# Uneven layer-1 blocks with a swapped-operand 32-sample tail, layer-1 bias folded into the weights, and one-hot work split into thirds in the schedule

A Trainium2 kernel in raw Bass, reviewed for correctness before it was run.

## The reference

~~~python
import numpy as np
import jax
import jax.numpy as jnp
def _softmax(x, axis=-1):
    return jax.nn.softmax(x, axis=axis)
def _gelu(x):
    return jax.nn.gelu(x, approximate=True)
def _silu(x):
    return jax.nn.silu(x)
def _sigmoid(x):
    return jax.nn.sigmoid(x)
def _layernorm(x, axis=-1, eps=1e-05):
    m = jnp.mean(x, axis=axis, keepdims=True)
    v = jnp.var(x, axis=axis, keepdims=True)
    return (x - m) / jnp.sqrt(v + eps)
def _scatter_add(tgt, idx, src, axis=0):
    return tgt.at[idx].add(src)
def _segment_sum(src, seg, n):
    return jax.ops.segment_sum(src, seg, n)
kernel_name = 'mk_dlrm_tower_d1_rec_r8_6732dc'
def setup_inputs(seed: int=0):
    np.random.seed(seed)
    _w = jnp.asarray
    def _rec_inputs():
        import jax
        import jax.numpy as jnp
        _tk = jax.random.key(seed)
        ids = jnp.stack([jax.random.randint(jax.random.fold_in(_tk, 200 + f), (512,), 0, v, jnp.int32) for f, v in enumerate([1250, 1250, 1250, 12500, 125000, 1000, 1000, 1000, 1250, 12500, 1250, 1250, 1000, 1250, 1000, 1250, 1000, 1250, 1250, 12500, 1250, 1000, 1250, 1250, 1250, 1250])], axis=1)
        tbl_0 = 0.05 * jax.random.normal(jax.random.fold_in(_tk, 500 + 0), (1250, 128), jnp.float32)
        tbl_1 = 0.05 * jax.random.normal(jax.random.fold_in(_tk, 500 + 1), (1250, 128), jnp.float32)
        tbl_2 = 0.05 * jax.random.normal(jax.random.fold_in(_tk, 500 + 2), (1250, 128), jnp.float32)
        tbl_3 = 0.05 * jax.random.normal(jax.random.fold_in(_tk, 500 + 3), (12500, 128), jnp.float32)
        tbl_4 = 0.05 * jax.random.normal(jax.random.fold_in(_tk, 500 + 4), (125000, 128), jnp.float32)
        tbl_5 = 0.05 * jax.random.normal(jax.random.fold_in(_tk, 500 + 5), (1000, 128), jnp.float32)
        tbl_6 = 0.05 * jax.random.normal(jax.random.fold_in(_tk, 500 + 6), (1000, 128), jnp.float32)
        tbl_7 = 0.05 * jax.random.normal(jax.random.fold_in(_tk, 500 + 7), (1000, 128), jnp.float32)
        tbl_8 = 0.05 * jax.random.normal(jax.random.fold_in(_tk, 500 + 8), (1250, 128), jnp.float32)
        tbl_9 = 0.05 * jax.random.normal(jax.random.fold_in(_tk, 500 + 9), (12500, 128), jnp.float32)
        tbl_10 = 0.05 * jax.random.normal(jax.random.fold_in(_tk, 500 + 10), (1250, 128), jnp.float32)
        tbl_11 = 0.05 * jax.random.normal(jax.random.fold_in(_tk, 500 + 11), (1250, 128), jnp.float32)
        tbl_12 = 0.05 * jax.random.normal(jax.random.fold_in(_tk, 500 + 12), (1000, 128), jnp.float32)
        tbl_13 = 0.05 * jax.random.normal(jax.random.fold_in(_tk, 500 + 13), (1250, 128), jnp.float32)
        tbl_14 = 0.05 * jax.random.normal(jax.random.fold_in(_tk, 500 + 14), (1000, 128), jnp.float32)
        tbl_15 = 0.05 * jax.random.normal(jax.random.fold_in(_tk, 500 + 15), (1250, 128), jnp.float32)
        tbl_16 = 0.05 * jax.random.normal(jax.random.fold_in(_tk, 500 + 16), (1000, 128), jnp.float32)
        tbl_17 = 0.05 * jax.random.normal(jax.random.fold_in(_tk, 500 + 17), (1250, 128), jnp.float32)
        tbl_18 = 0.05 * jax.random.normal(jax.random.fold_in(_tk, 500 + 18), (1250, 128), jnp.float32)
        tbl_19 = 0.05 * jax.random.normal(jax.random.fold_in(_tk, 500 + 19), (12500, 128), jnp.float32)
        tbl_20 = 0.05 * jax.random.normal(jax.random.fold_in(_tk, 500 + 20), (1250, 128), jnp.float32)
        tbl_21 = 0.05 * jax.random.normal(jax.random.fold_in(_tk, 500 + 21), (1000, 128), jnp.float32)
        tbl_22 = 0.05 * jax.random.normal(jax.random.fold_in(_tk, 500 + 22), (1250, 128), jnp.float32)
        tbl_23 = 0.05 * jax.random.normal(jax.random.fold_in(_tk, 500 + 23), (1250, 128), jnp.float32)
        tbl_24 = 0.05 * jax.random.normal(jax.random.fold_in(_tk, 500 + 24), (1250, 128), jnp.float32)
        tbl_25 = 0.05 * jax.random.normal(jax.random.fold_in(_tk, 500 + 25), (1250, 128), jnp.float32)
        _rk = jax.random.fold_in(_tk, 7)
        r_dense_x = -0.000514642 + 1.00011 * jax.random.normal(jax.random.fold_in(_rk, 101), (512, 128), jnp.float32)
        W_top1 = 0.0456912 * jax.random.normal(jax.random.fold_in(_tk, 801), (479, 512), jnp.float32)
        W_top2 = 0.0441942 * jax.random.normal(jax.random.fold_in(_tk, 802), (512, 256), jnp.float32)
        W_top3 = 0.0625 * jax.random.normal(jax.random.fold_in(_tk, 803), (256, 1), jnp.float32)
        b_top1 = jnp.zeros((512,), jnp.float32)
        b_top2 = jnp.zeros((256,), jnp.float32)
        return (r_dense_x, ids, tbl_0, tbl_1, tbl_2, tbl_3, tbl_4, tbl_5, tbl_6, tbl_7, tbl_8, tbl_9, tbl_10, tbl_11, tbl_12, tbl_13, tbl_14, tbl_15, tbl_16, tbl_17, tbl_18, tbl_19, tbl_20, tbl_21, tbl_22, tbl_23, tbl_24, tbl_25, W_top1, b_top1, W_top2, b_top2, W_top3)
    r_dense_x, ids, tbl_0, tbl_1, tbl_2, tbl_3, tbl_4, tbl_5, tbl_6, tbl_7, tbl_8, tbl_9, tbl_10, tbl_11, tbl_12, tbl_13, tbl_14, tbl_15, tbl_16, tbl_17, tbl_18, tbl_19, tbl_20, tbl_21, tbl_22, tbl_23, tbl_24, tbl_25, W_top1, b_top1, W_top2, b_top2, W_top3 = _rec_inputs()
    def _L0_rec_setup():
        import jax, jax.numpy as jnp
        import numpy as np
        F = 26
        D = 128
        B = 2048
        _TRIU_I, _TRIU_J = np.triu_indices(F + 1, k=1)
        _TRIU_I = jnp.asarray(_TRIU_I)
        _TRIU_J = jnp.asarray(_TRIU_J)
        key = jax.random.key(seed)
        k1, k2 = jax.random.split(key)
        sparse_x = jax.random.normal(k1, (B, F, D), dtype=jnp.float32)
        dense_x = jax.random.normal(k2, (B, D), dtype=jnp.float32)
        return {'sparse_x': sparse_x, 'dense_x': dense_x}
    _L0_rec_all = _L0_rec_setup()
    _L0_rec_in = {k: v for k, v in _L0_rec_all.items() if k in ()}
    del _L0_rec_all
    return {'r_dense_x': r_dense_x, 'ids': ids, 'tbl_0': tbl_0, 'tbl_1': tbl_1, 'tbl_2': tbl_2, 'tbl_3': tbl_3, 'tbl_4': tbl_4, 'tbl_5': tbl_5, 'tbl_6': tbl_6, 'tbl_7': tbl_7, 'tbl_8': tbl_8, 'tbl_9': tbl_9, 'tbl_10': tbl_10, 'tbl_11': tbl_11, 'tbl_12': tbl_12, 'tbl_13': tbl_13, 'tbl_14': tbl_14, 'tbl_15': tbl_15, 'tbl_16': tbl_16, 'tbl_17': tbl_17, 'tbl_18': tbl_18, 'tbl_19': tbl_19, 'tbl_20': tbl_20, 'tbl_21': tbl_21, 'tbl_22': tbl_22, 'tbl_23': tbl_23, 'tbl_24': tbl_24, 'tbl_25': tbl_25, 'W_top1': W_top1, 'b_top1': b_top1, 'W_top2': W_top2, 'b_top2': b_top2, 'W_top3': W_top3}
def reference(r_dense_x, ids, tbl_0, tbl_1, tbl_2, tbl_3, tbl_4, tbl_5, tbl_6, tbl_7, tbl_8, tbl_9, tbl_10, tbl_11, tbl_12, tbl_13, tbl_14, tbl_15, tbl_16, tbl_17, tbl_18, tbl_19, tbl_20, tbl_21, tbl_22, tbl_23, tbl_24, tbl_25, W_top1, b_top1, W_top2, b_top2, W_top3):
    import jax
    import jax.numpy as jnp
    def _L0_rec_ref(sparse_x, dense_x):
        import jax, jax.numpy as jnp
        import numpy as np
        F = 26
        D = 128
        B = 2048
        _TRIU_I, _TRIU_J = np.triu_indices(F + 1, k=1)
        _TRIU_I = jnp.asarray(_TRIU_I)
        _TRIU_J = jnp.asarray(_TRIU_J)
        combined = jnp.concatenate([sparse_x, dense_x[:, None, :]], axis=1)
        interact = jnp.einsum('bfd,bgd->bfg', combined, combined)
        return interact[:, _TRIU_I, _TRIU_J]
    e = jnp.stack([tbl_0[ids[:, 0]], tbl_1[ids[:, 1]], tbl_2[ids[:, 2]], tbl_3[ids[:, 3]], tbl_4[ids[:, 4]], tbl_5[ids[:, 5]], tbl_6[ids[:, 6]], tbl_7[ids[:, 7]], tbl_8[ids[:, 8]], tbl_9[ids[:, 9]], tbl_10[ids[:, 10]], tbl_11[ids[:, 11]], tbl_12[ids[:, 12]], tbl_13[ids[:, 13]], tbl_14[ids[:, 14]], tbl_15[ids[:, 15]], tbl_16[ids[:, 16]], tbl_17[ids[:, 17]], tbl_18[ids[:, 18]], tbl_19[ids[:, 19]], tbl_20[ids[:, 20]], tbl_21[ids[:, 21]], tbl_22[ids[:, 22]], tbl_23[ids[:, 23]], tbl_24[ids[:, 24]], tbl_25[ids[:, 25]]], axis=1)
    z = _L0_rec_ref(e, r_dense_x)
    z = z.reshape(z.shape[0], -1)
    h = jnp.concatenate([z, r_dense_x], axis=1)
    h = jnp.maximum(h @ W_top1 + b_top1, 0.0)
    h = jnp.maximum(h @ W_top2 + b_top2, 0.0)
    y = h @ W_top3
    return y
_drawn_inputs = setup_inputs
def setup_inputs(seed=0):
    import zlib
    import numpy as np
    out = dict(_drawn_inputs(seed))
    spreads = {'b_top1': (0.0, 0.1), 'b_top2': (0.0, 0.1)}
    factors = {}
    for name, (base, spread) in spreads.items():
        noise = np.random.default_rng([zlib.crc32(name.encode()), seed]).standard_normal(out[name].shape)
        drawn = base * np.exp(spread * noise) if base else spread * noise
        out[name] = jnp.asarray(drawn.astype(out[name].dtype))
    for name, factor in factors.items():
        out[name] = (out[name] * factor).astype(out[name].dtype)
    return out
~~~

## The kernel before

This version passed the check below.

~~~python
import numpy as np
from contextlib import ExitStack
import concourse.bass as bass
from concourse import mybir
F32 = mybir.dt.float32
BF16 = mybir.dt.bfloat16
I32 = mybir.dt.int32
I16 = mybir.dt.int16
ALU = mybir.AluOpType
ACT = mybir.ActivationFunctionType
P = 128
B = 512
D = 128
FEATURES = 26
ROWS = [1250, 1250, 1250, 12500, 125000, 1000, 1000, 1000, 1250, 12500, 1250, 1250, 1000,
        1250, 1000, 1250, 1000, 1250, 1250, 12500, 1250, 1000, 1250, 1250, 1250, 1250]
ONEHOT = [5, 6, 7, 12, 14]
GATHERED = [f for f in range(FEATURES) if f not in ONEHOT]
NG, NH = len(GATHERED), len(ONEHOT)
SLOTS = NG + NH + 1
SLOT_FEATURE = GATHERED + ONEHOT + [FEATURES]
PAD = 32
VH = 1000
HC = 8
HP = VH // HC
PARTS = 3
SG = P // NG
NGATHER = -(-B // SG)
STEP_SAMPLES = 2 * SG
STEPS = -(-B // STEP_SAMPLES)
GROUP = 4
PAIR = 2
UNITS = -(-STEPS // 2)
CQ = 7
XROWS = PAD - SLOTS
H1, H2 = 512, 256
C1, C2 = H1 // P, H2 // P
BN = 128
BLOCKS = B // BN
G_RING = 12
G_SEMS = 8
T_RING = 2
Z_RING = 3
WARM = 12
H_RING = 2
def gather_samples(g):
    return min(SG, B - g * SG)
def step_samples(k):
    return min(STEP_SAMPLES, B - k * STEP_SAMPLES)
def step_gathers(k):
    return [g for g in (2 * k, 2 * k + 1) if g < NGATHER]
def block_units(n):
    return -(-(n + 1) * BN // (2 * STEP_SAMPLES))
def columns(j):
    return min(CQ, SLOTS - j * CQ)
def tower(nc, table, gather_ids, gather_rows, hot_tables, hot_ids, x_t, x_rows, w1, b1, w2, b2, w3, out):
    with ExitStack() as ctx:
        def sb(name, shape, dt):
            return ctx.enter_context(nc.sbuf_tensor(name, shape, dt))
        def pb(name, shape, dt):
            return ctx.enter_context(nc.psum_tensor(name, shape, dt))
        def sem(name):
            return ctx.enter_context(nc.semaphore(name))
        ids_raw = sb("ids_raw", [SG * NG, NGATHER], I32)
        ids_rows = sb("ids_rows", [SG * NG, 2], F32)
        ids_clamped = sb("ids_clamped", [SG * NG, NGATHER], I32)
        row_ids = sb("row_ids", [SG * NG, NGATHER], I32)
        gathered = sb("gathered", [SG * NG, G_RING * 2, D], F32)
        identity = sb("identity", [P, P], F32)
        blank = sb("blank", [P, 512], BF16)
        hot_raw = sb("hot_raw", [HP, NH, B], I32)
        hot_clamped = sb("hot_clamped", [HP, NH, B], I16)
        chunk_row_i = sb("chunk_row_i", [HP, HC], I32)
        chunk_row = sb("chunk_row", [HP, HC], F32)
        tab = sb("tab", [HP, NH, HC * D], F32)
        part = sb("part", [HP, NH, PARTS, HC * D], BF16)
        mask = sb("mask", [HP, H_RING, HC, B], BF16)
        x_sb = sb("x_sb", [D, B], F32)
        emb = sb("emb", [D, B, PAD], F32)
        z = sb("z", [P, CQ, B], F32)
        w1_sb = sb("w1_sb", [P, CQ, H1], F32)
        w2_sb = sb("w2_sb", [P, C1, H2], F32)
        w3_sb = sb("w3_sb", [P, C2], F32)
        b1_sb = sb("b1_sb", [P, C1], F32)
        b2_sb = sb("b2_sb", [P, C2], F32)
        h1 = sb("h1", [P, C1, BN], F32)
        h2 = sb("h2", [P, C2, BN], F32)
        y = sb("y", [1, B], F32)
        p_t = pb("p_t", [P, T_RING, 512], F32)
        p_z = pb("p_z", [P, Z_RING, 512], F32)
        p_1 = pb("p_1", [P, 2, 512], F32)
        p_2 = pb("p_2", [P, 512], F32)
        ids_in = sem("ids_in")
        hot_ids_in = [sem(f"hot_ids_in{e}") for e in range(NH)]
        tab_in = [sem(f"tab_in{e}") for e in range(NH)]
        tab_half_in = sem("tab_half_in")
        x_in = sem("x_in")
        dense_in = sem("dense_in")
        blank_ready = sem("blank_ready")
        iota_done = sem("iota_done")
        zeroed = sem("zeroed")
        identity_ready = sem("identity_ready")
        ids_step = sem("ids_step")
        ids_ready = sem("ids_ready")
        gather_in = [sem(f"gather_in{i}") for i in range(G_SEMS)]
        chunk_row_ready = sem("chunk_row_ready")
        hot_ids_ready = sem("hot_ids_ready")
        mask_ready = sem("mask_ready")
        high_ready = sem("high_ready")
        rest_ready = sem("rest_ready")
        mid_ready = sem("mid_ready")
        low_ready = sem("low_ready")
        hot_done = sem("hot_done")
        hot_copied = sem("hot_copied")
        pad_ready = sem("pad_ready")
        x_copied = sem("x_copied")
        t_done = sem("t_done")
        t_copied = sem("t_copied")
        inter_done = sem("inter_done")
        z_low_copied = sem("z_low_copied")
        z_high_copied = sem("z_high_copied")
        z_pad_ready = sem("z_pad_ready")
        l1_done = sem("l1_done")
        h1_ready = sem("h1_ready")
        l2_done = sem("l2_done")
        h2_ready = sem("h2_ready")
        l3_done = sem("l3_done")
        y_ready = sem("y_ready")
        out_done = sem("out_done")
        N_DENSE = 9
        def copy_interactions(copy, u, quadrants, signal):
            steps = [k for k in (2 * u, 2 * u + 1) if k < STEPS]
            count = sum(step_samples(k) for k in steps) // GROUP
            first = 2 * u * STEP_SAMPLES
            for s in quadrants:
                src = p_z[32 * s:32 * s + SLOTS, u % Z_RING, 0:count * PAIR * SLOTS].rearrange("p (g c) -> p g c", g=count)
                for j in range(4):
                    dst = z[32 * j:32 * j + SLOTS, 0:columns(j), first:first + count * GROUP]
                    dst = dst.rearrange("p t (g s) -> p g t s", s=GROUP)
                    c = (s % PAIR) * SLOTS + j * CQ
                    last = copy(dst[:, :, :, s], src[:, :, c:c + columns(j)])
            last.then_inc(signal, 1)
        def half(h):
            return slice(h * HC * D // 2, (h + 1) * HC * D // 2)
        block = ctx.enter_context(nc.Block())
        @block.sync
        def _(sp):
            sp.dma_start(ids_raw[:], gather_ids).then_inc(ids_in, 16)
            sp.dma_start(hot_raw[:, 0, :], hot_ids[:, 0, :]).then_inc(hot_ids_in[0], 16)
            sp.dma_start(tab[:, 0, half(1)], hot_tables[0][:, half(1)]).then_inc(tab_half_in, 16)
            for e in range(1, NH):
                sp.dma_start(hot_raw[:, e, :], hot_ids[:, e, :]).then_inc(hot_ids_in[e], 16)
                sp.dma_start(tab[:, e, :], hot_tables[e]).then_inc(tab_in[e], 16)
            sp.dma_start(x_sb[:], x_t).then_inc(x_in, 16)
            sp.wait_ge(t_done, 5)
            for j in range(4):
                n = columns(j)
                sp.dma_start(z[32 * j + SLOTS:32 * j + PAD, 0:n, :], x_rows[j, :, 0:n, :]).then_inc(dense_in, 16)
            sp.dma_start(w1_sb[:], w1).then_inc(dense_in, 16)
            sp.dma_start(w2_sb[:], w2).then_inc(dense_in, 16)
            sp.dma_start(w3_sb[:], w3).then_inc(dense_in, 16)
            sp.dma_start(b1_sb[:], b1).then_inc(dense_in, 16)
            sp.dma_start(b2_sb[:], b2).then_inc(dense_in, 16)
            sp.wait_ge(y_ready, BLOCKS)
            sp.dma_start(out, y[:]).then_inc(out_done, 16)
            sp.wait_ge(out_done, 16)
        @block.gpsimd
        def _(pool):
            nc.gpsimd.iota(chunk_row_i[:], [[1, HC]], base=0, channel_multiplier=HC).then_inc(iota_done, 1)
            nc.gpsimd.memset(identity[:], 0.0).then_inc(zeroed, 1)
            pool.wait_ge(zeroed, 1)
            nc.gpsimd.affine_select(out=identity[:], in_=identity[:], compare_op=ALU.not_equal, fill=1.0,
                                    base=0, pattern=[[-1, P]], channel_multiplier=1).then_inc(identity_ready, 1)
            pool.wait_ge(ids_ready, 1)
            for k in range(STEPS):
                if k >= G_SEMS:
                    pool.wait_ge(gather_in[k % G_SEMS], 32 * (k // G_SEMS))
                if k >= G_RING:
                    pool.wait_ge(t_done, k - G_RING + 1)
                for g in step_gathers(k):
                    rows = gather_samples(g) * NG
                    nc.gpsimd.indirect_dma_start(
                        gathered[0:rows, g % (2 * G_RING), :], None, table,
                        bass.IndirectOffsetOnAxis(row_ids[0:rows, g:g + 1], 0)).then_inc(gather_in[k % G_SEMS], 16)
        @block.vector
        def _(dve):
            nc.vector.memset(blank[:], 0.0).then_inc(blank_ready, 1)
            dve.wait_ge(ids_in, 32)
            nc.vector.tensor_scalar(ids_clamped[:], ids_raw[:], 0.0, ids_rows[:, 0:1], ALU.max, ALU.min).then_inc(ids_step, 1)
            dve.wait_ge(ids_step, 1)
            nc.vector.tensor_scalar(row_ids[:], ids_clamped[:], ids_rows[:, 1:2], None, ALU.add).then_inc(ids_ready, 1)
            dve.wait_ge(iota_done, 1)
            nc.vector.tensor_copy(chunk_row[:], chunk_row_i[:]).then_inc(chunk_row_ready, 1)
            dve.wait_ge(chunk_row_ready, 1)
            def make_mask(e):
                dve.wait_ge(hot_ids_in[e], 16)
                nc.vector.tensor_scalar(hot_clamped[:, e, :], hot_raw[:, e, :], 0, VH - 1, ALU.max, ALU.min).then_inc(hot_ids_ready, 1)
                dve.wait_ge(hot_ids_ready, e + 1)
                if e >= H_RING:
                    dve.wait_ge(hot_done, e - H_RING + 1)
                for c in range(HC):
                    nc.vector.tensor_scalar(mask[:, e % H_RING, c, :], hot_clamped[:, e, :], chunk_row[:, c:c + 1],
                                            None, ALU.is_equal).then_inc(mask_ready, 1)
            def make_rest(e):
                for h in range(2):
                    dve.wait_ge(high_ready, 2 * e + h + 1)
                    nc.vector.tensor_tensor(tab[:, e, half(h)], tab[:, e, half(h)], part[:, e, 0, half(h)],
                                            ALU.subtract).then_inc(rest_ready, 1)
            def make_low(e):
                for h in range(2):
                    dve.wait_ge(mid_ready, 2 * e + h + 1)
                    nc.vector.tensor_tensor(part[:, e, 2, half(h)], tab[:, e, half(h)], part[:, e, 1, half(h)],
                                            ALU.subtract).then_inc(low_ready, 1)
            make_mask(0)
            make_rest(0)
            make_low(0)
            make_mask(1)
            for e in range(1, NH):
                make_rest(e)
                if e + 1 < NH:
                    make_mask(e + 1)
                make_low(e)
            nc.vector.memset(z[96:128, CQ - 1, :], 0.0).then_inc(z_pad_ready, 1)
            nc.vector.memset(emb[:, :, SLOTS:PAD], 0.0).then_inc(pad_ready, 1)
            def layer1_out(n, bank):
                if n >= 1:
                    dve.wait_ge(l2_done, n)
                dve.wait_ge(l1_done, 2 * n + bank + 1)
                for c in (2 * bank, 2 * bank + 1):
                    at = c % 2 * BN
                    last = nc.vector.tensor_scalar(h1[0:64, c, 0:BN], p_1[0:64, c // 2, at:at + BN],
                                                   b1_sb[0:64, c:c + 1], 0.0, ALU.add, ALU.max)
                last.then_inc(h1_ready, 1)
            dve.wait_ge(dense_in, 16 * N_DENSE)
            for what, i in ORDER:
                if what == "interact" and (i % 2 == 1 or i == STEPS - 1):
                    dve.wait_ge(inter_done, i // 2 + 1)
                    copy_interactions(nc.vector.tensor_copy, i // 2, (0, 1), z_low_copied)
                if what == "layer1" and i % 2 == 1:
                    layer1_out(i // C1, i % C1 // 2)
        @block.scalar
        def _(act):
            act.dma_start(ids_rows[:], gather_rows).then_inc(ids_in, 16)
            act.dma_start(tab[:, 0, half(0)], hot_tables[0][:, half(0)]).then_inc(tab_in[0], 16)
            def cut_high(e):
                act.wait_ge(tab_in[e], 16)
                for h in range(2):
                    if e == 0 and h == 1:
                        act.wait_ge(tab_half_in, 16)
                    nc.scalar.copy(part[:, e, 0, half(h)], tab[:, e, half(h)]).then_inc(high_ready, 1)
            def cut_mid(e):
                for h in range(2):
                    act.wait_ge(rest_ready, 2 * e + h + 1)
                    nc.scalar.copy(part[:, e, 1, half(h)], tab[:, e, half(h)]).then_inc(mid_ready, 1)
            def copy_hot(e):
                act.wait_ge(hot_done, e + 1)
                nc.scalar.copy(emb[:, :, NG + e], p_1[:, e % 2, :]).then_inc(hot_copied, 1)
            def copy_t(k):
                act.wait_ge(t_done, k + 1)
                n = step_samples(k)
                first = k * STEP_SAMPLES
                nc.scalar.copy(emb[:, first:first + n, 0:NG],
                               p_t[:, k % T_RING, 0:n * NG].rearrange("p (n f) -> p n f", f=NG)).then_inc(t_copied, 1)
            def layer1_out(n, bank):
                if n >= 1:
                    act.wait_ge(l2_done, n)
                act.wait_ge(l1_done, 2 * n + bank + 1)
                for c in (2 * bank, 2 * bank + 1):
                    at = c % 2 * BN
                    last = nc.scalar.activation(h1[64:128, c, 0:BN], p_1[64:128, c // 2, at:at + BN],
                                                ACT.Relu, bias=b1_sb[64:128, c:c + 1])
                last.then_inc(h1_ready, 1)
            def layer2_out(n):
                act.wait_ge(l2_done, n + 1)
                if n >= 1:
                    act.wait_ge(l3_done, n)
                for c in range(C2):
                    last = nc.scalar.activation(h2[:, c, 0:BN], p_2[:, c * BN:(c + 1) * BN],
                                                ACT.Relu, bias=b2_sb[:, c:c + 1])
                last.then_inc(h2_ready, 1)
            def layer3_out(n):
                act.wait_ge(l3_done, n + 1)
                nc.scalar.copy(y[:, n * BN:(n + 1) * BN], p_2[0:1, 0:BN]).then_inc(y_ready, 1)
            cut_high(0)
            cut_mid(0)
            cut_high(1)
            act.wait_ge(x_in, 16)
            nc.scalar.copy(emb[:, :, SLOTS - 1], x_sb[:]).then_inc(x_copied, 1)
            for what, i in transposes_first(ORDER):
                if what == "hot":
                    if i + 2 < NH:
                        cut_high(i + 2)
                    if i + 1 < NH:
                        cut_mid(i + 1)
                    copy_hot(i)
                if what == "transpose":
                    copy_t(i)
                if what == "interact" and (i % 2 == 1 or i == STEPS - 1):
                    if i == 1:
                        act.wait_ge(dense_in, 16 * N_DENSE)
                    u = i // 2
                    act.wait_ge(inter_done, u + 1)
                    copy_interactions(nc.scalar.copy, u, (2, 3), z_high_copied)
                if what == "layer1" and i % 2 == 1:
                    layer1_out(i // C1, i % C1 // 2)
                if what == "layer2":
                    layer2_out(i)
                if what == "layer3":
                    layer3_out(i)
        @block.tensor
        def _(pe):
            def one_hot(e):
                if e >= 2:
                    pe.wait_ge(hot_copied, e - 1)
                for i, ready in enumerate((high_ready, mid_ready, low_ready)):
                    for c in range(HC):
                        if c % (HC // 2) == 0:
                            pe.wait_ge(ready, 2 * e + c // (HC // 2) + 1)
                        if i == 0:
                            pe.wait_ge(mask_ready, e * HC + c + 1)
                        last = nc.tensor.matmul(p_1[:, e % 2, :], part[:, e, i, c * D:(c + 1) * D], mask[:, e % H_RING, c, :],
                                                start=(i == 0 and c == 0), stop=(i == PARTS - 1 and c == HC - 1))
                last.then_inc(hot_done, 1)
            def transpose(k):
                if k == 0:
                    pe.wait_ge(identity_ready, 1)
                pe.wait_ge(gather_in[k % G_SEMS], 16 * len(step_gathers(k)) + 32 * (k // G_SEMS))
                if k >= T_RING:
                    pe.wait_ge(t_copied, k - T_RING + 1)
                at = 0
                for g in step_gathers(k):
                    rows = gather_samples(g) * NG
                    last = nc.tensor.transpose(p_t[:, k % T_RING, at:at + rows], gathered[0:rows, g % (2 * G_RING), :],
                                               identity[0:rows, 0:rows])
                    at += rows
                last.then_inc(t_done, 1)
            def interact(k):
                if k == 0:
                    pe.wait_ge(hot_copied, NH)
                    pe.wait_ge(pad_ready, 1)
                    pe.wait_ge(x_copied, 1)
                u = k // 2
                if k % 2 == 0 and u >= Z_RING:
                    pe.wait_ge(z_low_copied, u - Z_RING + 1)
                    pe.wait_ge(z_high_copied, u - Z_RING + 1)
                pe.wait_ge(t_copied, k + 1)
                w = PAIR * SLOTS
                for g in range(step_samples(k) // GROUP):
                    at = (k % 2 * (STEP_SAMPLES // GROUP) + g) * w
                    for half in range(2):
                        first = k * STEP_SAMPLES + g * GROUP + half * PAIR
                        last = nc.tensor.matmul(p_z[64 * half:64 * half + 64, u % Z_RING, at:at + w],
                                                emb[:, first:first + PAIR, :], emb[:, first:first + PAIR, 0:SLOTS],
                                                start=True, stop=True)
                if k % 2 == 1 or k == STEPS - 1:
                    last.then_inc(inter_done, 1)
            def layer1(n, c):
                if c == 0:
                    pe.wait_ge(z_low_copied, block_units(n))
                    pe.wait_ge(z_high_copied, block_units(n))
                if n == 0 and c == 0:
                    pe.wait_ge(dense_in, 16 * N_DENSE)
                    pe.wait_ge(z_pad_ready, 1)
                if n >= 1 and c % 2 == 0:
                    pe.wait_ge(h1_ready, 4 * n - 2 + c)
                at = c % 2 * BN
                for t in range(CQ):
                    last = nc.tensor.matmul(p_1[:, c // 2, at:at + BN], w1_sb[:, t, c * P:(c + 1) * P],
                                            z[:, t, n * BN:(n + 1) * BN], start=(t == 0), stop=(t == CQ - 1))
                if c % 2 == 1:
                    last.then_inc(l1_done, 1)
            def layer2(n):
                pe.wait_ge(h1_ready, 4 * (n + 1))
                if n >= 1:
                    pe.wait_ge(y_ready, n)
                for m in range(C2):
                    for c in range(C1):
                        last = nc.tensor.matmul(p_2[:, m * BN:(m + 1) * BN], w2_sb[:, c, m * P:(m + 1) * P],
                                                h1[:, c, 0:BN], start=(c == 0), stop=(c == C1 - 1))
                last.then_inc(l2_done, 1)
            def layer3(n):
                pe.wait_ge(h2_ready, n + 1)
                for c in range(C2):
                    last = nc.tensor.matmul(p_2[0:1, 0:BN], w3_sb[:, c:c + 1], h2[:, c, 0:BN],
                                            start=(c == 0), stop=(c == C2 - 1))
                last.then_inc(l3_done, 1)
            pe.wait_ge(blank_ready, 1)
            for i in range(WARM):
                nc.tensor.matmul(p_2[:], blank[:, 0:P], blank[:], start=True, stop=True)
            for what, i in ORDER:
                if what == "hot":
                    one_hot(i)
                if what == "transpose":
                    transpose(i)
                if what == "interact":
                    interact(i)
                if what == "layer1":
                    layer1(i // C1, i % C1)
                if what == "layer2":
                    layer2(i)
                if what == "layer3":
                    layer3(i)
def order():
    now = START
    done = {}
    todo = []
    next_of = dict.fromkeys(TIMES, 0)
    last = {"transpose": STEPS, "interact": STEPS, "hot": NH, "layer1": BLOCKS * C1, "layer2": BLOCKS, "layer3": BLOCKS}
    def at(what, i):
        never = float("inf")
        if what == "transpose":
            return GATHER_START + GATHER_STEP * (i + 1)
        if what == "hot":
            return START
        if what == "interact":
            return max(done.get(("transpose", min(i + 1, STEPS - 1)), never), done.get(("hot", NH - 1), never) + COPY,
                       done.get(("transpose", i), never) + COPY)
        if what == "layer1":
            return done.get(("interact", min(2 * block_units(i // C1), STEPS) - 1), never) + 2 * COPY
        if what == "layer2":
            return done.get(("layer1", C1 * i + C1 - 1), never) + 2 * COPY
        return done.get(("layer2", i), never) + 2 * COPY
    while any(next_of[w] < last[w] for w in last):
        open_work = [(w, next_of[w]) for w in TIMES if next_of[w] < last[w]]
        ready = [x for x in open_work if at(*x) <= now]
        if not ready:
            now = min(at(*x) for x in open_work)
            continue
        what, i = ready[0]
        now += TIMES[what]
        done[what, i] = now
        next_of[what] += 1
        todo.append((what, i))
    return todo
def transposes_first(todo):
    todo = list(todo)
    for n in range(len(todo) - 1):
        if todo[n][0] == "interact" and todo[n + 1][0] == "transpose" and todo[n + 1][1] < STEPS - 1:
            todo[n], todo[n + 1] = todo[n + 1], todo[n]
    return todo
START, GATHER_START, GATHER_STEP, COPY = 6.5, 6.4, 2.08, 0.6
TIMES = {"transpose": 0.22, "interact": 0.48, "layer3": 0.5, "layer2": 1.8, "layer1": 1.5, "hot": 5.2}
ORDER = order()
def kernel(**inputs):
    import concourse.bacc as bacc
    from concourse.bass_utils import run_bass_kernel_spmd as run
    a = {name: np.asarray(v) for name, v in inputs.items()}
    ids = a["ids"]
    table = np.concatenate([a[f"tbl_{f}"] for f in GATHERED])
    padded = np.zeros((NGATHER * SG, NG), ids.dtype)
    padded[:B] = ids[:, GATHERED]
    gather_ids = padded.reshape(NGATHER, SG * NG).T
    rows = [ROWS[f] for f in GATHERED]
    first = [sum(rows[:i]) for i in range(NG)]
    gather_rows = np.array([[r - 1, s] for r, s in zip(rows, first)] * SG, np.float32)
    hot_tables = np.stack([a[f"tbl_{f}"].reshape(HP, HC * D) for f in ONEHOT])
    hot_ids = ids[:, ONEHOT].T
    x = a["r_dense_x"]
    w1 = np.zeros((4, PAD, CQ, H1), np.float32)
    x_rows = np.zeros((4, XROWS, CQ, B), np.float32)
    pair = {}
    for i in range(FEATURES + 1):
        for j in range(i + 1, FEATURES + 1):
            pair[i, j] = len(pair)
    for q in range(1, SLOTS):
        for p in range(q):
            w1[q // CQ, p, q % CQ] = a["W_top1"][pair[tuple(sorted((SLOT_FEATURE[p], SLOT_FEATURE[q])))]]
    for d in range(D):
        c, r = divmod(d, XROWS)
        w1[c // CQ, SLOTS + r, c % CQ] = a["W_top1"][len(pair) + d]
        x_rows[c // CQ, r, c % CQ] = x[:, d]
    arrays = {
        "table": table,
        "gather_ids": gather_ids,
        "gather_rows": gather_rows,
        "hot_tables": hot_tables,
        "hot_ids": hot_ids.reshape(1, NH * B),
        "x_t": x.T,
        "x_rows": x_rows,
        "w1": w1.reshape(P, CQ, H1),
        "b1": a["b_top1"].reshape(C1, P).T,
        "w2": a["W_top2"].reshape(C1, P, H2).transpose(1, 0, 2),
        "b2": a["b_top2"].reshape(C2, P).T,
        "w3": a["W_top3"].reshape(C2, P).T,
    }
    arrays = {f"in_{name}": np.ascontiguousarray(v) for name, v in arrays.items()}
    nc = bacc.Bacc("TRN2", target_bir_lowering=False, num_devices=1)
    args = {name[3:]: nc.dram_tensor(name, v.shape, mybir.dt.from_np(v.dtype), kind="ExternalInput").ap()
            for name, v in arrays.items()}
    args["hot_ids"] = args["hot_ids"].rearrange("o (e b) -> (o e) b", e=NH).partition_broadcast(HP)
    out = nc.dram_tensor("out_y", (1, B), F32, kind="ExternalOutput").ap()
    tower(nc, out=out, **args)
    result = run(nc, [arrays], core_ids=[0]).results[0]["out_y"]
    return result.reshape(B, 1)
~~~

## The change

The batch is cut into blocks of 192, 160, 128 and 32 samples, so that little work is left once the last gathers arrive. The last 32 samples run layer 1 with operands swapped: four 32-partition column tiles, one per chunk of hidden units, share one bank, and one transpose brings the result back to hidden-on-partition form. The layer-1 bias becomes one more weight row against a row of ones, so each bank leaves PSUM in a single relu per engine. The one-hot matmuls are issued in three pieces per table, so gathered transposes can slip between them.

~~~diff
--- before.py
+++ after.py
@@ -34,10 +34,12 @@
 CQ = 7
 XROWS = PAD - SLOTS
 H1, H2 = 512, 256
 C1, C2 = H1 // P, H2 // P
-BN = 128
-BLOCKS = B // BN
+BLOCK_AT = [0, 192, 352, 480, B]
+BLOCKS = len(BLOCK_AT) - 1
+BN = 192
+TAIL = B - BLOCK_AT[-2]
 G_RING = 12
 G_SEMS = 8
 T_RING = 2
 Z_RING = 3
@@ -48,13 +50,15 @@
 def step_samples(k):
     return min(STEP_SAMPLES, B - k * STEP_SAMPLES)
 def step_gathers(k):
     return [g for g in (2 * k, 2 * k + 1) if g < NGATHER]
+def block_samples(n):
+    return BLOCK_AT[n + 1] - BLOCK_AT[n]
 def block_units(n):
-    return -(-(n + 1) * BN // (2 * STEP_SAMPLES))
+    return -(-BLOCK_AT[n + 1] // (2 * STEP_SAMPLES))
 def columns(j):
     return min(CQ, SLOTS - j * CQ)
-def tower(nc, table, gather_ids, gather_rows, hot_tables, hot_ids, x_t, x_rows, w1, b1, w2, b2, w3, out):
+def tower(nc, table, gather_ids, gather_rows, hot_tables, hot_ids, x_t, x_rows, w1, w2, b2, w3, out):
     with ExitStack() as ctx:
         def sb(name, shape, dt):
             return ctx.enter_context(nc.sbuf_tensor(name, shape, dt))
         def pb(name, shape, dt):
@@ -80,11 +84,11 @@
         z = sb("z", [P, CQ, B], F32)
         w1_sb = sb("w1_sb", [P, CQ, H1], F32)
         w2_sb = sb("w2_sb", [P, C1, H2], F32)
         w3_sb = sb("w3_sb", [P, C2], F32)
-        b1_sb = sb("b1_sb", [P, C1], F32)
         b2_sb = sb("b2_sb", [P, C2], F32)
         h1 = sb("h1", [P, C1, BN], F32)
+        tail_rows = sb("tail_rows", [P, P], F32)
         h2 = sb("h2", [P, C2, BN], F32)
         y = sb("y", [1, B], F32)
         p_t = pb("p_t", [P, T_RING, 512], F32)
         p_z = pb("p_z", [P, Z_RING, 512], F32)
@@ -120,15 +124,18 @@
         z_low_copied = sem("z_low_copied")
         z_high_copied = sem("z_high_copied")
         z_pad_ready = sem("z_pad_ready")
         l1_done = sem("l1_done")
+        tail_done = sem("tail_done")
+        tail_rows_ready = sem("tail_rows_ready")
+        tail_turned = sem("tail_turned")
         h1_ready = sem("h1_ready")
         l2_done = sem("l2_done")
         h2_ready = sem("h2_ready")
         l3_done = sem("l3_done")
         y_ready = sem("y_ready")
         out_done = sem("out_done")
-        N_DENSE = 9
+        N_DENSE = 8
         def copy_interactions(copy, u, quadrants, signal):
             steps = [k for k in (2 * u, 2 * u + 1) if k < STEPS]
             count = sum(step_samples(k) for k in steps) // GROUP
             first = 2 * u * STEP_SAMPLES
@@ -158,9 +165,8 @@
                 sp.dma_start(z[32 * j + SLOTS:32 * j + PAD, 0:n, :], x_rows[j, :, 0:n, :]).then_inc(dense_in, 16)
             sp.dma_start(w1_sb[:], w1).then_inc(dense_in, 16)
             sp.dma_start(w2_sb[:], w2).then_inc(dense_in, 16)
             sp.dma_start(w3_sb[:], w3).then_inc(dense_in, 16)
-            sp.dma_start(b1_sb[:], b1).then_inc(dense_in, 16)
             sp.dma_start(b2_sb[:], b2).then_inc(dense_in, 16)
             sp.wait_ge(y_ready, BLOCKS)
             sp.dma_start(out, y[:]).then_inc(out_done, 16)
             sp.wait_ge(out_done, 16)
@@ -225,20 +231,27 @@
             def layer1_out(n, bank):
                 if n >= 1:
                     dve.wait_ge(l2_done, n)
                 dve.wait_ge(l1_done, 2 * n + bank + 1)
-                for c in (2 * bank, 2 * bank + 1):
-                    at = c % 2 * BN
-                    last = nc.vector.tensor_scalar(h1[0:64, c, 0:BN], p_1[0:64, c // 2, at:at + BN],
-                                                   b1_sb[0:64, c:c + 1], 0.0, ALU.add, ALU.max)
-                last.then_inc(h1_ready, 1)
-            dve.wait_ge(dense_in, 16 * N_DENSE)
+                size = block_samples(n)
+                nc.vector.tensor_scalar(h1[0:64, 2 * bank:2 * bank + 2, 0:size],
+                                        p_1[0:64, bank, 0:2 * BN].rearrange("p (c n) -> p c n", c=2)[:, :, 0:size],
+                                        0.0, None, ALU.max).then_inc(h1_ready, 1)
+            def tail_out():
+                dve.wait_ge(tail_done, 1)
+                nc.vector.tensor_scalar(tail_rows[:], p_1[:, 0, 0:P], 0.0, None, ALU.max).then_inc(tail_rows_ready, 1)
+                dve.wait_ge(tail_turned, 1)
+                dve.wait_ge(l2_done, BLOCKS - 1)
+                nc.vector.tensor_copy(h1[0:64, :, 0:TAIL],
+                                      p_1[0:64, 1, 0:P].rearrange("p (c n) -> p c n", c=C1)[:, :, 0:TAIL]).then_inc(h1_ready, 1)
             for what, i in ORDER:
                 if what == "interact" and (i % 2 == 1 or i == STEPS - 1):
                     dve.wait_ge(inter_done, i // 2 + 1)
                     copy_interactions(nc.vector.tensor_copy, i // 2, (0, 1), z_low_copied)
                 if what == "layer1" and i % 2 == 1:
                     layer1_out(i // C1, i % C1 // 2)
+                if what == "tail":
+                    tail_out()
         @block.scalar
         def _(act):
             act.dma_start(ids_rows[:], gather_rows).then_inc(ids_in, 16)
             act.dma_start(tab[:, 0, half(0)], hot_tables[0][:, half(0)]).then_inc(tab_in[0], 16)
@@ -264,36 +277,44 @@
             def layer1_out(n, bank):
                 if n >= 1:
                     act.wait_ge(l2_done, n)
                 act.wait_ge(l1_done, 2 * n + bank + 1)
-                for c in (2 * bank, 2 * bank + 1):
-                    at = c % 2 * BN
-                    last = nc.scalar.activation(h1[64:128, c, 0:BN], p_1[64:128, c // 2, at:at + BN],
-                                                ACT.Relu, bias=b1_sb[64:128, c:c + 1])
-                last.then_inc(h1_ready, 1)
+                size = block_samples(n)
+                nc.scalar.activation(h1[64:128, 2 * bank:2 * bank + 2, 0:size],
+                                     p_1[64:128, bank, 0:2 * BN].rearrange("p (c n) -> p c n", c=2)[:, :, 0:size],
+                                     ACT.Relu).then_inc(h1_ready, 1)
+            def tail_out():
+                act.wait_ge(tail_turned, 1)
+                act.wait_ge(l2_done, BLOCKS - 1)
+                nc.scalar.copy(h1[64:128, :, 0:TAIL],
+                               p_1[64:128, 1, 0:P].rearrange("p (c n) -> p c n", c=C1)[:, :, 0:TAIL]).then_inc(h1_ready, 1)
             def layer2_out(n):
                 act.wait_ge(l2_done, n + 1)
                 if n >= 1:
                     act.wait_ge(l3_done, n)
+                size = block_samples(n)
                 for c in range(C2):
-                    last = nc.scalar.activation(h2[:, c, 0:BN], p_2[:, c * BN:(c + 1) * BN],
+                    last = nc.scalar.activation(h2[:, c, 0:size], p_2[:, c * BN:c * BN + size],
                                                 ACT.Relu, bias=b2_sb[:, c:c + 1])
                 last.then_inc(h2_ready, 1)
             def layer3_out(n):
                 act.wait_ge(l3_done, n + 1)
-                nc.scalar.copy(y[:, n * BN:(n + 1) * BN], p_2[0:1, 0:BN]).then_inc(y_ready, 1)
+                size = block_samples(n)
+                nc.scalar.copy(y[:, BLOCK_AT[n]:BLOCK_AT[n + 1]], p_2[0:1, 0:size]).then_inc(y_ready, 1)
             cut_high(0)
             cut_mid(0)
             cut_high(1)
             act.wait_ge(x_in, 16)
             nc.scalar.copy(emb[:, :, SLOTS - 1], x_sb[:]).then_inc(x_copied, 1)
             for what, i in transposes_first(ORDER):
                 if what == "hot":
-                    if i + 2 < NH:
-                        cut_high(i + 2)
-                    if i + 1 < NH:
-                        cut_mid(i + 1)
-                    copy_hot(i)
+                    e, i = divmod(i, PARTS)
+                    if i == 0 and e + 1 < NH:
+                        cut_mid(e + 1)
+                    if i == 1 and e + 2 < NH:
+                        cut_high(e + 2)
+                    if i == PARTS - 1:
+                        copy_hot(e)
                 if what == "transpose":
                     copy_t(i)
                 if what == "interact" and (i % 2 == 1 or i == STEPS - 1):
                     if i == 1:
@@ -302,26 +323,28 @@
                     act.wait_ge(inter_done, u + 1)
                     copy_interactions(nc.scalar.copy, u, (2, 3), z_high_copied)
                 if what == "layer1" and i % 2 == 1:
                     layer1_out(i // C1, i % C1 // 2)
+                if what == "tail":
+                    tail_out()
                 if what == "layer2":
                     layer2_out(i)
                 if what == "layer3":
                     layer3_out(i)
         @block.tensor
         def _(pe):
-            def one_hot(e):
-                if e >= 2:
+            def one_hot(e, i):
+                if e >= 2 and i == 0:
                     pe.wait_ge(hot_copied, e - 1)
-                for i, ready in enumerate((high_ready, mid_ready, low_ready)):
-                    for c in range(HC):
-                        if c % (HC // 2) == 0:
-                            pe.wait_ge(ready, 2 * e + c // (HC // 2) + 1)
-                        if i == 0:
-                            pe.wait_ge(mask_ready, e * HC + c + 1)
-                        last = nc.tensor.matmul(p_1[:, e % 2, :], part[:, e, i, c * D:(c + 1) * D], mask[:, e % H_RING, c, :],
-                                                start=(i == 0 and c == 0), stop=(i == PARTS - 1 and c == HC - 1))
-                last.then_inc(hot_done, 1)
+                for c in range(HC):
+                    if c % (HC // 2) == 0:
+                        pe.wait_ge((high_ready, mid_ready, low_ready)[i], 2 * e + c // (HC // 2) + 1)
+                    if i == 0:
+                        pe.wait_ge(mask_ready, e * HC + c + 1)
+                    last = nc.tensor.matmul(p_1[:, e % 2, :], part[:, e, i, c * D:(c + 1) * D], mask[:, e % H_RING, c, :],
+                                            start=(i == 0 and c == 0), stop=(i == PARTS - 1 and c == HC - 1))
+                if i == PARTS - 1:
+                    last.then_inc(hot_done, 1)
             def transpose(k):
                 if k == 0:
                     pe.wait_ge(identity_ready, 1)
                 pe.wait_ge(gather_in[k % G_SEMS], 16 * len(step_gathers(k)) + 32 * (k // G_SEMS))
@@ -364,39 +387,54 @@
                 if n >= 1 and c % 2 == 0:
                     pe.wait_ge(h1_ready, 4 * n - 2 + c)
                 at = c % 2 * BN
                 for t in range(CQ):
-                    last = nc.tensor.matmul(p_1[:, c // 2, at:at + BN], w1_sb[:, t, c * P:(c + 1) * P],
-                                            z[:, t, n * BN:(n + 1) * BN], start=(t == 0), stop=(t == CQ - 1))
+                    last = nc.tensor.matmul(p_1[:, c // 2, at:at + block_samples(n)], w1_sb[:, t, c * P:(c + 1) * P],
+                                            z[:, t, BLOCK_AT[n]:BLOCK_AT[n + 1]], start=(t == 0), stop=(t == CQ - 1))
                 if c % 2 == 1:
                     last.then_inc(l1_done, 1)
+            def tail():
+                pe.wait_ge(z_low_copied, UNITS)
+                pe.wait_ge(z_high_copied, UNITS)
+                pe.wait_ge(h1_ready, 4 * (BLOCKS - 1))
+                for t in range(CQ):
+                    for c in range(C1):
+                        last = nc.tensor.matmul(p_1[32 * c:32 * c + TAIL, 0, 0:P], z[:, t, B - TAIL:B],
+                                                w1_sb[:, t, c * P:(c + 1) * P], start=(t == 0), stop=(t == CQ - 1))
+                last.then_inc(tail_done, 1)
+                pe.wait_ge(tail_rows_ready, 1)
+                nc.tensor.transpose(p_1[:, 1, 0:P], tail_rows[:], identity[:]).then_inc(tail_turned, 1)
             def layer2(n):
-                pe.wait_ge(h1_ready, 4 * (n + 1))
+                pe.wait_ge(h1_ready, 4 * (n + 1) if n < BLOCKS - 1 else 4 * n + 2)
                 if n >= 1:
                     pe.wait_ge(y_ready, n)
+                size = block_samples(n)
                 for m in range(C2):
                     for c in range(C1):
-                        last = nc.tensor.matmul(p_2[:, m * BN:(m + 1) * BN], w2_sb[:, c, m * P:(m + 1) * P],
-                                                h1[:, c, 0:BN], start=(c == 0), stop=(c == C1 - 1))
+                        last = nc.tensor.matmul(p_2[:, m * BN:m * BN + size], w2_sb[:, c, m * P:(m + 1) * P],
+                                                h1[:, c, 0:size], start=(c == 0), stop=(c == C1 - 1))
                 last.then_inc(l2_done, 1)
             def layer3(n):
                 pe.wait_ge(h2_ready, n + 1)
+                size = block_samples(n)
                 for c in range(C2):
-                    last = nc.tensor.matmul(p_2[0:1, 0:BN], w3_sb[:, c:c + 1], h2[:, c, 0:BN],
+                    last = nc.tensor.matmul(p_2[0:1, 0:size], w3_sb[:, c:c + 1], h2[:, c, 0:size],
                                             start=(c == 0), stop=(c == C2 - 1))
                 last.then_inc(l3_done, 1)
             pe.wait_ge(blank_ready, 1)
             for i in range(WARM):
                 nc.tensor.matmul(p_2[:], blank[:, 0:P], blank[:], start=True, stop=True)
             for what, i in ORDER:
                 if what == "hot":
-                    one_hot(i)
+                    one_hot(i // PARTS, i % PARTS)
                 if what == "transpose":
                     transpose(i)
                 if what == "interact":
                     interact(i)
                 if what == "layer1":
                     layer1(i // C1, i % C1)
+                if what == "tail":
+                    tail()
                 if what == "layer2":
                     layer2(i)
                 if what == "layer3":
                     layer3(i)
@@ -404,31 +442,35 @@
     now = START
     done = {}
     todo = []
     next_of = dict.fromkeys(TIMES, 0)
-    last = {"transpose": STEPS, "interact": STEPS, "hot": NH, "layer1": BLOCKS * C1, "layer2": BLOCKS, "layer3": BLOCKS}
+    count = {"transpose": STEPS, "interact": STEPS, "hot": NH * PARTS, "layer1": (BLOCKS - 1) * C1, "tail": 1,
+             "layer2": BLOCKS, "layer3": BLOCKS}
     def at(what, i):
-        never = float("inf")
+        def end(*piece):
+            return done.get(piece, float("inf"))
         if what == "transpose":
-            return GATHER_START + GATHER_STEP * (i + 1)
+            return max(GATHER_START + GATHER_STEP * (i + 1), FIRST_GATHER)
         if what == "hot":
             return START
         if what == "interact":
-            return max(done.get(("transpose", min(i + 1, STEPS - 1)), never), done.get(("hot", NH - 1), never) + COPY,
-                       done.get(("transpose", i), never) + COPY)
+            return max(end("transpose", min(i + 1, STEPS - 1)), end("transpose", i) + COPY, end("hot", NH * PARTS - 1) + COPY)
         if what == "layer1":
-            return done.get(("interact", min(2 * block_units(i // C1), STEPS) - 1), never) + 2 * COPY
+            return end("interact", min(2 * block_units(i // C1), STEPS) - 1) + 2 * COPY
+        if what == "tail":
+            return max(end("interact", STEPS - 1), end("layer1", (BLOCKS - 1) * C1 - 1)) + COPY
         if what == "layer2":
-            return done.get(("layer1", C1 * i + C1 - 1), never) + 2 * COPY
-        return done.get(("layer2", i), never) + 2 * COPY
-    while any(next_of[w] < last[w] for w in last):
-        open_work = [(w, next_of[w]) for w in TIMES if next_of[w] < last[w]]
+            return max(end("tail", 0) if i == BLOCKS - 1 else end("layer1", C1 * i + C1 - 1),
+                       end("layer3", i - 1) if i > 0 else 0) + 2 * COPY
+        return end("layer2", i) + 2 * COPY
+    while any(next_of[w] < count[w] for w in count):
+        open_work = [(w, next_of[w]) for w in TIMES if next_of[w] < count[w]]
         ready = [x for x in open_work if at(*x) <= now]
         if not ready:
             now = min(at(*x) for x in open_work)
             continue
         what, i = ready[0]
-        now += TIMES[what]
+        now += TIMES[what] * (block_samples(i if what == "layer2" else i // C1) / P if what in ("layer1", "layer2") and i // C1 < BLOCKS - 1 else 1)
         done[what, i] = now
         next_of[what] += 1
         todo.append((what, i))
     return todo
@@ -437,10 +479,10 @@
     for n in range(len(todo) - 1):
         if todo[n][0] == "interact" and todo[n + 1][0] == "transpose" and todo[n + 1][1] < STEPS - 1:
             todo[n], todo[n + 1] = todo[n + 1], todo[n]
     return todo
-START, GATHER_START, GATHER_STEP, COPY = 6.5, 6.4, 2.08, 0.6
-TIMES = {"transpose": 0.22, "interact": 0.48, "layer3": 0.5, "layer2": 1.8, "layer1": 1.5, "hot": 5.2}
+START, FIRST_GATHER, GATHER_START, GATHER_STEP, COPY = 6.5, 14.5, 6.4, 2.08, 0.6
+TIMES = {"transpose": 0.22, "interact": 0.48, "layer3": 0.6, "layer2": 1.75, "tail": 3.0, "layer1": 1.5, "hot": 1.73}
 ORDER = order()
 def kernel(**inputs):
     import concourse.bacc as bacc
     from concourse.bass_utils import run_bass_kernel_spmd as run
@@ -468,8 +510,11 @@
     for d in range(D):
         c, r = divmod(d, XROWS)
         w1[c // CQ, SLOTS + r, c % CQ] = a["W_top1"][len(pair) + d]
         x_rows[c // CQ, r, c % CQ] = x[:, d]
+    c, r = divmod(D, XROWS)
+    w1[c // CQ, SLOTS + r, c % CQ] = a["b_top1"]
+    x_rows[c // CQ, r, c % CQ] = 1
     arrays = {
         "table": table,
         "gather_ids": gather_ids,
         "gather_rows": gather_rows,
@@ -477,9 +522,8 @@
         "hot_ids": hot_ids.reshape(1, NH * B),
         "x_t": x.T,
         "x_rows": x_rows,
         "w1": w1.reshape(P, CQ, H1),
-        "b1": a["b_top1"].reshape(C1, P).T,
         "w2": a["W_top2"].reshape(C1, P, H2).transpose(1, 0, 2),
         "b2": a["b_top2"].reshape(C2, P).T,
         "w3": a["W_top3"].reshape(C2, P).T,
     }
~~~

## The check

The check is the build for the chip, then a run in the instruction-level simulator with its race detector on. The run must end, and the outputs must be finite and agree with the reference within bounds. The ways it can end:

A. it passes
B. a data race: two accesses to the same memory (SBUF, PSUM or DRAM) that nothing orders, a PSUM bank conflict among them
C. a semaphore race: a wait that different increments can meet, or an increment or clear that is not ordered with a wait and can change what the wait sees
D. deadlock or hang: instructions wait on each other for ever, whether the build finds the cycle, the simulator stops, or the run times out
E. NaN or inf turns up in an output or on the way
F. wrong values: finite, but they differ from the reference by more than the check allows
G. a read of memory that was never written or still holds another tile's data, or an access out of bounds
H. the build refuses the kernel: no space, an operand or instruction that the hardware rules do not allow, or a check of the builder such as low-precision accumulation
I. the chip stops the program with an error

## The review, before the run

**Issue order and deadlock.** PE, DVE and ACT follow `ORDER`, so it was traced with the new times.
- Hot pieces run from 6.5 to about 35.1, with transposes between them.
- `layer1 0` starts at 45.28, after interact 15 and 16. `layer2 0` follows `layer1 3` and comes before `layer1 4`; `layer2 1` comes before `layer1 8`.
- The end is `layer1 10`, interact 42, `layer1 11`, `tail`, `layer2 2`, `layer3 2`, `layer2 3`, `layer3 3`.

The tail therefore comes before `layer2(2)`, the riskiest placement.
- PE tail waits `h1_ready` 12, met by `layer1_out(2, *)`; those need `l2_done` 2, already issued.
- DVE then gives `tail_rows_ready`, and PE transposes and gives `tail_turned`.
- DVE and ACT both stop at `wait_ge(l2_done, BLOCKS - 1)`.
- PE `layer2(2)` needs `h1_ready` 12 and `y_ready` 2. `layer3(1)` is at about 88, so `layer3_out(1)` is already behind ACT.
- `layer2(3)` needs `h1_ready` 14 and `y_ready` 3, and both arrive. No cycle.

**Hot pieces.** ACT issues `cut_mid(e+1)` at (e,0), `cut_high(e+2)` at (e,1) and `copy_hot(e)` at (e,2).
- `cut_mid(e+1)` needs `make_rest(e+1)`, behind `make_mask(e+1)` (`hot_done` e) and `make_low(e)`. Both depend only on earlier pieces.
- PE piece (e,2) needs `make_low(e)`, behind `make_mask(e+1)`, which needs only one-hot e-1. Safe.
- The group in `p_1[:, e % 2]` stays open across pieces, but the transposes between them write `p_t` banks.

**Semaphore counts.**
- `h1_ready`: 4 per block for three blocks, plus 2, gives 14.
- `l1_done`: 6, and the largest wait is 6.
- `dense_in`: 4 + w1, w2, w3, b2 = 8, equal to `N_DENSE`.
- `y_ready`: 4.
- `wait_ge(h1_ready, 4 * n - 2 + c)` could by itself mix DVE and ACT increments. In this order `layer2(n-1)` has already waited for 4n.

**Buffer reuse.**
- `p_1` bank 0 is rewritten by the tail after all 12 reads. Bank 1 receives the transpose after `tail_rows_ready`.
- The tail overwrites `h1` only after `layer2(2)`.
- DVE and ACT share bank 1 on partitions 0–63 and 64–127, which are different quadrants.
- DVE no longer waits on `dense_in`. Its interaction copies into `z` cover rows 32j to 32j+26, while the DMA writes 32j+27 to 32j+31. They are disjoint.

**Tail accumulation.** This deserves the least trust. Four groups are open at once in one bank, with `start=(t == 0)` interleaved over c. Outputs are `p_1[32 * c:32 * c + TAIL, 0, 0:P]`, exactly one quadrant each. The Trainium skill's PSUM page says a first matmul clears bits per bank and written quadrant, so no start clears a neighbour. Its TensorE page lists output partitions 0, 32, 64 and 96 as column tiles. What remains open is a builder objection to partition 96, or a simulator that clears bits more coarsely.

**Layouts.**
- `tail_rows[32c+s, h]` transposes to `p_1[h, 1, 32c+s]`. The view `(c n)` with c=4 gives `h1[h, c, s]`. Correct.
- Layer 1 writes at `c % 2 * BN`, and the view of `0:2 * BN` has stride 192, so size 160 reads only written columns.
- The largest PSUM column that layer 1 writes is 384, below 512.
- `block_units` gives 8, 15 and 20 units, covering 192, 360 and 480 samples. The tail waits for all 22.

**Bias.** `divmod(128, 5)` is (25, 3), hence group 3, row 30, column 4. The last x feature uses row 2 there, so the slot is free, and `columns(3)` = 6 includes column 4 in the DMA. Relu comes after the bias on both paths.

**Space and operands.** SBUF totals about 205 400 bytes per partition, below the roughly 208 KiB usable on the skill's SBUF page. PSUM stays at eight banks. `ACT.Relu` without a bias relies on the default of zero.

**Numerics.** The new arithmetic stays fp32. Only the place where the bias is added and the tail's operand order change.

Chances: A 0.75, B 0.04, C 0.02, D 0.03, E 0.01, F 0.05, G 0.02, H 0.07, I 0.01.
Forecast: A.

## The result

The version passed the check.

## An earlier try

An earlier version of this change deadlocked:

~~~text
DeadlockException: Deadlock detected!
simulate(): machine quiescent with 40 timeline(s) still parked — deadlock:
  core 0 I-1110: parked on SemWait { wait: SyncWait { sync_type: semaphore, id: 150, ant_name: Some("l2_done"), wait_mode: sem_ge_imm, wait_value: Some(4), wait_reg: None }, receive_overhead_ns: 4 }
  core 0 I-2002: parked on DeviceAcquire { device: Engine { engine: PE, component: WAIT_STAGE }, role: OTHER, parts: DeviceParts { mask: 65535, mode: 0 } }
  core 0 I-2002: parked on SemWait { wait: SyncWait { sync_type: semaphore, id: 153, ant_name: Some("y_ready"), wait_mode: sem_ge_imm, wait_value: Some(3), wait_reg: None }, receive_overhead_ns: 29 }
  core 0 I-2003: parked on DeviceAcquire { device: Engine { engine: PE, component: WAIT_STAGE }, role: OTHER, parts: DeviceParts { mask: 65535, mode: 0 } }
  core 0 I-2004: parked on DeviceAcquire { device: Engine { engine: PE, component: WAIT_STAGE }, role: OTHER, parts: DeviceParts { mask: 65535, mode: 0 } }
  core 0 I-2005: parked on DeviceAcquire { device: Engine { engine: PE, component: WAIT_STAGE }, role: OTHER, parts: DeviceParts { mask: 65535, mode: 0 } }
[cut]
~~~

From that version to this one:

~~~diff
--- before.py
+++ after.py
@@ -35,9 +35,10 @@
 XROWS = PAD - SLOTS
 H1, H2 = 512, 256
 C1, C2 = H1 // P, H2 // P
-BN = 160
-BLOCKS = -(-B // BN)
-TAIL = B - (BLOCKS - 1) * BN
+BLOCK_AT = [0, 192, 352, 480, B]
+BLOCKS = len(BLOCK_AT) - 1
+BN = 192
+TAIL = B - BLOCK_AT[-2]
 G_RING = 12
 G_SEMS = 8
 T_RING = 2
@@ -51,9 +52,9 @@
 def step_gathers(k):
     return [g for g in (2 * k, 2 * k + 1) if g < NGATHER]
 def block_samples(n):
-    return min(BN, B - n * BN)
+    return BLOCK_AT[n + 1] - BLOCK_AT[n]
 def block_units(n):
-    return -(-min((n + 1) * BN, B) // (2 * STEP_SAMPLES))
+    return -(-BLOCK_AT[n + 1] // (2 * STEP_SAMPLES))
 def columns(j):
     return min(CQ, SLOTS - j * CQ)
 def tower(nc, table, gather_ids, gather_rows, hot_tables, hot_ids, x_t, x_rows, w1, w2, b2, w3, out):
@@ -231,8 +232,9 @@
                 if n >= 1:
                     dve.wait_ge(l2_done, n)
                 dve.wait_ge(l1_done, 2 * n + bank + 1)
-                nc.vector.tensor_scalar(h1[0:64, 2 * bank:2 * bank + 2, :],
-                                        p_1[0:64, bank, 0:2 * BN].rearrange("p (c n) -> p c n", c=2),
+                size = block_samples(n)
+                nc.vector.tensor_scalar(h1[0:64, 2 * bank:2 * bank + 2, 0:size],
+                                        p_1[0:64, bank, 0:2 * BN].rearrange("p (c n) -> p c n", c=2)[:, :, 0:size],
                                         0.0, None, ALU.max).then_inc(h1_ready, 1)
             def tail_out():
                 dve.wait_ge(tail_done, 1)
@@ -276,8 +278,9 @@
                 if n >= 1:
                     act.wait_ge(l2_done, n)
                 act.wait_ge(l1_done, 2 * n + bank + 1)
-                nc.scalar.activation(h1[64:128, 2 * bank:2 * bank + 2, :],
-                                     p_1[64:128, bank, 0:2 * BN].rearrange("p (c n) -> p c n", c=2),
+                size = block_samples(n)
+                nc.scalar.activation(h1[64:128, 2 * bank:2 * bank + 2, 0:size],
+                                     p_1[64:128, bank, 0:2 * BN].rearrange("p (c n) -> p c n", c=2)[:, :, 0:size],
                                      ACT.Relu).then_inc(h1_ready, 1)
             def tail_out():
                 act.wait_ge(tail_turned, 1)
@@ -296,7 +299,7 @@
             def layer3_out(n):
                 act.wait_ge(l3_done, n + 1)
                 size = block_samples(n)
-                nc.scalar.copy(y[:, n * BN:n * BN + size], p_2[0:1, 0:size]).then_inc(y_ready, 1)
+                nc.scalar.copy(y[:, BLOCK_AT[n]:BLOCK_AT[n + 1]], p_2[0:1, 0:size]).then_inc(y_ready, 1)
             cut_high(0)
             cut_mid(0)
             cut_high(1)
@@ -385,8 +388,8 @@
                     pe.wait_ge(h1_ready, 4 * n - 2 + c)
                 at = c % 2 * BN
                 for t in range(CQ):
-                    last = nc.tensor.matmul(p_1[:, c // 2, at:at + BN], w1_sb[:, t, c * P:(c + 1) * P],
-                                            z[:, t, n * BN:(n + 1) * BN], start=(t == 0), stop=(t == CQ - 1))
+                    last = nc.tensor.matmul(p_1[:, c // 2, at:at + block_samples(n)], w1_sb[:, t, c * P:(c + 1) * P],
+                                            z[:, t, BLOCK_AT[n]:BLOCK_AT[n + 1]], start=(t == 0), stop=(t == CQ - 1))
                 if c % 2 == 1:
                     last.then_inc(l1_done, 1)
             def tail():
@@ -456,7 +459,8 @@
         if what == "tail":
             return max(end("interact", STEPS - 1), end("layer1", (BLOCKS - 1) * C1 - 1)) + COPY
         if what == "layer2":
-            return (end("tail", 0) if i == BLOCKS - 1 else end("layer1", C1 * i + C1 - 1)) + 2 * COPY
+            return max(end("tail", 0) if i == BLOCKS - 1 else end("layer1", C1 * i + C1 - 1),
+                       end("layer3", i - 1) if i > 0 else 0) + 2 * COPY
         return end("layer2", i) + 2 * COPY
     while any(next_of[w] < count[w] for w in count):
         open_work = [(w, next_of[w]) for w in TIMES if next_of[w] < count[w]]
@@ -465,7 +469,7 @@
             now = min(at(*x) for x in open_work)
             continue
         what, i = ready[0]
-        now += TIMES[what]
+        now += TIMES[what] * (block_samples(i if what == "layer2" else i // C1) / P if what in ("layer1", "layer2") and i // C1 < BLOCKS - 1 else 1)
         done[what, i] = now
         next_of[what] += 1
         todo.append((what, i))
@@ -477,7 +481,7 @@
             todo[n], todo[n + 1] = todo[n + 1], todo[n]
     return todo
 START, FIRST_GATHER, GATHER_START, GATHER_STEP, COPY = 6.5, 14.5, 6.4, 2.08, 0.6
-TIMES = {"transpose": 0.22, "interact": 0.48, "layer3": 0.6, "layer2": 2.2, "tail": 3.0, "layer1": 1.9, "hot": 1.73}
+TIMES = {"transpose": 0.22, "interact": 0.48, "layer3": 0.6, "layer2": 1.75, "tail": 3.0, "layer1": 1.5, "hot": 1.73}
 ORDER = order()
 def kernel(**inputs):
     import concourse.bacc as bacc
~~~

## Why

**Order of layer 3 and layer 2.** The earlier try deadlocked here.

In that try, `l2_done` >= 4 is a wait that only ACT's `layer2_out(3)` makes. `y_ready` >= 3 is a wait that only PE's `layer2(3)` makes.

In code order, PE had `layer2(3)` ahead of `layer3(2)`, and ACT, following the same `ORDER`, had `layer2_out(3)` ahead of `layer3_out(2)`. PE's `layer2(3)` waited for `y_ready` 3, which only `layer3_out(2)` gives. ACT could not reach that, because it stood at `layer2_out(3)` waiting for `l2_done` 4, which only PE's `layer2(3)` gives.

The scheduler had let `layer2` start `2 * COPY` after the tail and did not look at layer 3. This version adds `end("layer3", i - 1) if i > 0 else 0`. It makes the order match the wait `pe.wait_ge(y_ready, n)`.

The term is still needed with the new times. Let L be the end of `layer1 11`.
- The tail runs from L+0.6 to L+3.6.
- `layer2 2` takes 1.75 and ends at L+5.35.
- Without the term, `layer2 3` is ready at L+4.8 and is taken first, because `layer3 2` is ready only at L+6.55. That is the same cycle (by count, not run).
- With the term, `layer3 2` ends at L+7.15 and `layer2 3` starts at L+8.35.

**Tail before `layer2(2)`.** ACT's `tail_out` waits for `act.wait_ge(l2_done, BLOCKS - 1)`, which is 3. PE's `layer2(2)` gives it after `h1_ready` 12 and `y_ready` 2. The second comes from `layer3_out(1)`, which is ahead of `tail_out` on ACT because `layer3(1)` is scheduled at about 88, well before the tail. No term in `at` for the tail requires this; only the times and the priority given by the order of `TIMES` bring it about. With `layer3(1)` behind the tail, the engines would lock (not run).

**Four open groups in one bank.** `p_1[32 * c:32 * c + TAIL, 0, 0:P]` with `TAIL` = 32 gives each c its own 32-partition quadrant, so `start=(t == 0)` for one c clears no bits of another. The simulator follows the written bits, and the values agreed with the reference. A tail above 32 samples would make the slices overlap, and the last would run past partition 127 (not run).

**Reuse of `p_1` and `h1`.** The tail starts after `pe.wait_ge(h1_ready, 4 * (BLOCKS - 1))`, when all 12 evacuations are done. Its transpose waits for `tail_rows_ready`. The tail overwrites `h1` only after `l2_done` 3. Without that wait, the tail copy could land before or while `layer2(2)` reads `h1`.

**Block sizes.** Layer 1 writes at `c % 2 * BN`, and the evacuation views `0:2 * BN` with c=2, so the stride is 192 on both sides. A view with stride `size` would take wrong columns for the 160 and 128 blocks.

**Bias row.** `divmod(D, XROWS)` is (25, 3), giving group 3, row 30, column 4. The last feature holds row 29. Column 4 lies within `columns(3)` = 6. In column 6 of that group the DMA would not reach it, and the zero memset would drop the bias.

**Counts.** `dense_in` has 8 transfers against `N_DENSE = 8`. `h1_ready` reaches 14, which is `4 * n + 2` for n = 3.

**Not settled.** Block sizes, `TIMES` and the new term changed together, so no run tests the term alone. `wait_ge(h1_ready, 4 * n - 2 + c)` would let increments of DVE and ACT stand in for each other in another order. Here `layer2(n-1)` has already waited for 4n.

## On a chip

The four interleaved tail groups need written bits to be cleared per quadrant on the chip as well; this rests on the PSUM rule cited in the review, not on a chip run of this kernel. The order in `ORDER` is fixed at build time, so slower gathers on a chip can cost time but cannot change it. Nothing shown gives this kernel's fp32 error or timing on the chip.

## The review in hindsight

The forecast was right. The deciding step was writing out the end of `ORDER` ("`tail`, `layer2 2`, `layer3 2`, `layer2 3`, `layer3 3`") and setting each wait against it, including "`layer2(3)` needs `h1_ready` 14 and `y_ready` 3, and both arrive". The wait for `y_ready` 3 is one of the two on which the earlier try locked; the other was ACT's wait for `l2_done` 4.

One flaw is real. The review read the safe order off the trace and did not name the term `end("layer3", i - 1) if i > 0 else 0` that produces it, so it did not say how little separates this version from a deadlock. It gave "least trust" to the tail accumulation and called the tail before `layer2(2)` the riskiest placement, while the earlier try broke in the order of `layer3(2)` and `layer2(3)`. Comparing each cross-engine wait in `layer2` with the terms of `at("layer2", i)` would have shown the dependence; comparing the waits of `tail_out` with `at("tail", i)` would have shown that the tail's need for `layer3(1)` is met by times and priority alone.

## What to carry to other kernels

When a cost model writes one issue order that several engines follow, compare every cross-engine wait with the scheduler's readiness terms. A wait without a matching term can become a cycle when a time or block size changes. Look most closely at a piece that waits for a buffer's reader on another engine, such as `y_ready` here. When several accumulation groups, each with its own `start`, are open in one PSUM bank, check that no two of their outputs share a 32-partition quadrant.
